# Attention phase: the output-side transfers move from the GpSimd queue to the SP queue, the softmax reciprocal moves to VectorE, the fp16 high part moves to ScalarE, and the stacked Q and K loads are split

A Trainium2 kernel in raw Bass, reviewed for correctness before it was run.

## The reference

~~~python
import numpy as np
import jax
import jax.numpy as jnp
def _softmax(x, axis=-1):
    return jax.nn.softmax(x, axis=axis)
def _gelu(x):
    return jax.nn.gelu(x, approximate=True)
def _silu(x):
    return jax.nn.silu(x)
def _sigmoid(x):
    return jax.nn.sigmoid(x)
def _layernorm(x, axis=-1, eps=1e-05):
    m = jnp.mean(x, axis=axis, keepdims=True)
    v = jnp.var(x, axis=axis, keepdims=True)
    return (x - m) / jnp.sqrt(v + eps)
def _scatter_add(tgt, idx, src, axis=0):
    return tgt.at[idx].add(src)
def _segment_sum(src, seg, n):
    return jax.ops.segment_sum(src, seg, n)
kernel_name = 'mk_flamingo_gated_d1_seqx_r4_4a680b'
def setup_inputs(seed: int=0):
    np.random.seed(seed)
    _w = jnp.asarray
    def _rec_inputs():
        import jax
        import jax.numpy as jnp
        _rk = jax.random.key(seed)
        x = 7.22e-05 + 1 * jax.random.normal(jax.random.fold_in(_rk, 1), (16, 256, 256), jnp.float32)
        _lenS = 256 - jax.random.randint(jax.random.fold_in(_rk, 7), (16,), 0, max(1, 256 // 4) + 1, jnp.int32)
        _lenS2 = 256 - jax.random.randint(jax.random.fold_in(_rk, 8), (16,), 0, max(1, 256 // 4) + 1, jnp.int32)
        _ctx_1024P = jax.random.normal(jax.random.fold_in(_rk, 11), (16, 16, 256), jnp.float32)
        _ctx_1024c = jax.random.dirichlet(jax.random.fold_in(_rk, 511), 0.3 * jnp.ones((16,), jnp.float32), (16, 256))
        _ctx_1024t = jnp.einsum('bsk,bkd->bsd', _ctx_1024c, _ctx_1024P)
        _ctx_1024t = _ctx_1024t * jax.lax.rsqrt(jnp.mean(jnp.square(_ctx_1024t)) + 1e-12) * 0.953939
        ctx_1024 = 4.13588e-05 + 0.999923 * (_ctx_1024t + 0.3 * jax.random.normal(jax.random.fold_in(_rk, 611), (16, 256, 256), jnp.float32))
        _g = jax.random.normal(jax.random.fold_in(_rk, 9001), (2, 1), jnp.float32)
        _g = jnp.sign(_g) * jnp.maximum(jnp.abs(_g), 1.0) + (_g == 0) * 1.0
        g_xattn = _g[0]
        g_ffn = _g[1]
        return (x, ctx_1024, g_xattn, g_ffn)
    x, ctx_1024, g_xattn, g_ffn = _rec_inputs()
    def _L0_xattn_setup():
        import jax, jax.numpy as jnp
        import numpy as np
        EMBED_DIM = 256
        NUM_HEADS = 16
        HEAD_DIM = EMBED_DIM // NUM_HEADS
        key = jax.random.key(seed)
        ks = jax.random.split(key, 11)
        B, S, D = (4, 512, EMBED_DIM)
        scale = 1.0 / np.sqrt(D)
        inp = {'Q': jax.random.normal(ks[0], (B, S, D), jnp.float32), 'K': jax.random.normal(ks[1], (B, S, D), jnp.float32), 'V': jax.random.normal(ks[2], (B, S, D), jnp.float32), 'Wq': jax.random.normal(ks[3], (D, D), jnp.float32) * scale, 'bq': jax.random.normal(ks[4], (D,), jnp.float32) * 0.01, 'Wk': jax.random.normal(ks[5], (D, D), jnp.float32) * scale, 'bk': jax.random.normal(ks[6], (D,), jnp.float32) * 0.01, 'Wv': jax.random.normal(ks[7], (D, D), jnp.float32) * scale, 'bv': jax.random.normal(ks[8], (D,), jnp.float32) * 0.01, 'Wo': jax.random.normal(ks[9], (D, D), jnp.float32) * scale, 'bo': jax.random.normal(ks[10], (D,), jnp.float32) * 0.01}
        return inp
    _L0_xattn_all = _L0_xattn_setup()
    _L0_xattn_in = {k: v for k, v in _L0_xattn_all.items() if k in ('Wq', 'bq', 'Wk', 'bk', 'Wv', 'bv', 'Wo', 'bo')}
    del _L0_xattn_all
    def _L0_ffn_setup():
        import jax, jax.numpy as jnp
        import numpy as np
        BLOCK = 32
        W_BITS = 4
        ACT_BITS = 16
        def act_qdq(x):
            qmax = 2.0 ** (ACT_BITS - 1) - 1.0
            scale = jnp.maximum(jnp.max(jnp.abs(x)) / qmax, 1e-12)
            return jnp.clip(jnp.round(x / scale), -qmax - 1.0, qmax) * scale
        def fixed_qdq_u16(x):
            scale = 1.0 / 65536.0
            return jnp.clip(jnp.round(x / scale), 0.0, 65535.0) * scale
        def lpbq_dequant(w):
            O, I = w.shape
            qmax = 2.0 ** (W_BITS - 1) - 1.0
            wb = w.reshape(O, I // BLOCK, BLOCK)
            s = jnp.maximum(jnp.max(jnp.abs(wb), axis=-1, keepdims=True) / qmax, 1e-12)
            wq = jnp.clip(jnp.round(wb / s), -qmax - 1.0, qmax) * s
            return wq.reshape(O, I)
        key = jax.random.key(seed)
        k1, k2, k3, k4 = jax.random.split(key, 4)
        B, S, H, I = (2, 1024, 256, 768)
        x = jax.random.normal(k1, (B, S, H), jnp.float32)
        w_gate = jax.random.normal(k2, (I, H), jnp.float32) * 0.02
        w_up = jax.random.normal(k3, (I, H), jnp.float32) * 0.02
        w_down = jax.random.normal(k4, (H, I), jnp.float32) * 0.02
        return {'x': x, 'w_gate': w_gate, 'w_up': w_up, 'w_down': w_down}
    _L0_ffn_all = _L0_ffn_setup()
    _L0_ffn_in = {k: v for k, v in _L0_ffn_all.items() if k in ('w_gate', 'w_up', 'w_down')}
    del _L0_ffn_all
    return {'x': x, 'ctx_1024': ctx_1024, 'g_xattn': g_xattn, 'g_ffn': g_ffn, 'L0_xattn_Wq': _L0_xattn_in['Wq'], 'L0_xattn_bq': _L0_xattn_in['bq'], 'L0_xattn_Wk': _L0_xattn_in['Wk'], 'L0_xattn_bk': _L0_xattn_in['bk'], 'L0_xattn_Wv': _L0_xattn_in['Wv'], 'L0_xattn_bv': _L0_xattn_in['bv'], 'L0_xattn_Wo': _L0_xattn_in['Wo'], 'L0_xattn_bo': _L0_xattn_in['bo'], 'L0_ffn_w_gate': _L0_ffn_in['w_gate'], 'L0_ffn_w_up': _L0_ffn_in['w_up'], 'L0_ffn_w_down': _L0_ffn_in['w_down']}
def reference(x, ctx_1024, g_xattn, g_ffn, L0_xattn_Wq, L0_xattn_bq, L0_xattn_Wk, L0_xattn_bk, L0_xattn_Wv, L0_xattn_bv, L0_xattn_Wo, L0_xattn_bo, L0_ffn_w_gate, L0_ffn_w_up, L0_ffn_w_down):
    import jax
    import jax.numpy as jnp
    def _L0_xattn_ref(Q, K, V, Wq, bq, Wk, bk, Wv, bv, Wo, bo):
        import jax, jax.numpy as jnp
        import numpy as np
        EMBED_DIM = 256
        NUM_HEADS = 16
        HEAD_DIM = EMBED_DIM // NUM_HEADS
        B, S, D = Q.shape
        H, Hd = (NUM_HEADS, HEAD_DIM)
        q = Q @ Wq.T + bq
        k = K @ Wk.T + bk
        v = V @ Wv.T + bv
        q = q.reshape(B, S, H, Hd).transpose(0, 2, 1, 3)
        k = k.reshape(B, S, H, Hd).transpose(0, 2, 1, 3)
        v = v.reshape(B, S, H, Hd).transpose(0, 2, 1, 3)
        scores = jnp.einsum('bhqd,bhkd->bhqk', q, k) / jnp.sqrt(jnp.float32(Hd))
        attn = jax.nn.softmax(scores, axis=-1)
        out = jnp.einsum('bhqk,bhkd->bhqd', attn, v)
        out = out.transpose(0, 2, 1, 3).reshape(B, S, D)
        return out @ Wo.T + bo
    def _L0_ffn_ref(x, w_gate, w_up, w_down):
        import jax, jax.numpy as jnp
        import numpy as np
        BLOCK = 32
        W_BITS = 4
        ACT_BITS = 16
        def act_qdq(x):
            qmax = 2.0 ** (ACT_BITS - 1) - 1.0
            scale = jnp.maximum(jnp.max(jnp.abs(x)) / qmax, 1e-12)
            return jnp.clip(jnp.round(x / scale), -qmax - 1.0, qmax) * scale
        def fixed_qdq_u16(x):
            scale = 1.0 / 65536.0
            return jnp.clip(jnp.round(x / scale), 0.0, 65535.0) * scale
        def lpbq_dequant(w):
            O, I = w.shape
            qmax = 2.0 ** (W_BITS - 1) - 1.0
            wb = w.reshape(O, I // BLOCK, BLOCK)
            s = jnp.maximum(jnp.max(jnp.abs(wb), axis=-1, keepdims=True) / qmax, 1e-12)
            wq = jnp.clip(jnp.round(wb / s), -qmax - 1.0, qmax) * s
            return wq.reshape(O, I)
        x = act_qdq(x)
        up = act_qdq(x @ lpbq_dequant(w_up).T)
        gate = act_qdq(x @ lpbq_dequant(w_gate).T)
        sig = fixed_qdq_u16(jax.nn.sigmoid(gate))
        gate = act_qdq(gate * sig)
        o = act_qdq(gate * up)
        return o @ lpbq_dequant(w_down).T
    x = x + jnp.tanh(g_xattn[0]) * _L0_xattn_ref(_layernorm(x, axis=-1), ctx_1024, ctx_1024, L0_xattn_Wq, L0_xattn_bq, L0_xattn_Wk, L0_xattn_bk, L0_xattn_Wv, L0_xattn_bv, L0_xattn_Wo, L0_xattn_bo)
    x = x + jnp.tanh(g_ffn[0]) * _L0_ffn_ref(_layernorm(x, axis=-1), L0_ffn_w_gate, L0_ffn_w_up, L0_ffn_w_down)
    return x
_drawn_inputs = setup_inputs
def setup_inputs(seed=0):
    import zlib
    import numpy as np
    out = dict(_drawn_inputs(seed))
    spreads = {}
    factors = {'L0_xattn_bq': 35.621, 'L0_xattn_bk': 64.0, 'L0_xattn_bv': 8.0, 'L0_xattn_bo': 7.816}
    for name, (base, spread) in spreads.items():
        noise = np.random.default_rng([zlib.crc32(name.encode()), seed]).standard_normal(out[name].shape)
        drawn = base * np.exp(spread * noise) if base else spread * noise
        out[name] = jnp.asarray(drawn.astype(out[name].dtype))
    for name, factor in factors.items():
        out[name] = (out[name] * factor).astype(out[name].dtype)
    return out
~~~

## The kernel before

This version passed the check below.

Parts that the change does not touch are left out, as marked.

~~~python
from contextlib import ExitStack
import concourse.bass as bass
from concourse import mybir
ALU = mybir.AluOpType
ACT = mybir.ActivationFunctionType
AX = mybir.AxisListType
F32 = mybir.dt.float32
F16 = mybir.dt.float16
I16 = mybir.dt.int16
U16 = mybir.dt.uint16
RMAX = bass.bass_isa.ReduceOp.absmax
P = 128
EPS = 1e-5
WS = 16.0
FS = 256.0
MS = 64.0
HD = 16
NH = 16
PAIRS = NH // 2
QMAX = 32767.0
LEVELS = 65536.0
def attention(nc, t, x, ctx, out):
    NB, S, D = x.shape
    KT = S // P
    SPAN = range(-3, NB + 2)
    FIRST = 4
    LAST = FIRST + 3 * ((NB - 3 - FIRST) // 3) - 1
    xv = x.rearrange("b (p t) d -> b p t d", t=KT)
    cv = ctx.rearrange("b (p t) d -> b p t d", t=KT)
    ov = out.rearrange("b (p t) d -> b p t d", t=KT)
    qk_dram = nc.dram_tensor("qk_dram", (3, 4, 2, HD, 4 * KT * S), F16, kind="Internal").ap()
    rec_dram = nc.dram_tensor("rec_dram", (3, 4, 4 * S), F32, kind="Internal").ap()
    with ExitStack() as es:
        def sb(name, shape, dt):
            return es.enter_context(nc.sbuf_tensor(name, shape, dt))
        def pb(name, shape, dt):
            return es.enter_context(nc.psum_tensor(name, shape, dt))
        def sem(name):
            return es.enter_context(nc.semaphore(name))
# ... lines 40 to 46 left out
        bqk = sb("bqk", [P, 2, 2], F32)
        bqk_s = sb("bqk_s", [P, 2, 2], F32)
        bv = sb("bv", [P, D], F32)
        bo = sb("bo", [P, D], F32)
        tbo = sb("tbo", [P, D], F32)
        gx = sb("gx", [P, 1], F32)
        tg = sb("tg", [P, 1], F32)
        tgs = sb("tgs", [P, 1], F32)
        half = sb("half", [P, KT], F32)
        one = sb("one", [P, 32], F32)
        xt = sb("xt", [P, 3, KT, D], F32)
        ct = sb("ct", [P, KT, D], F32)
        xn = sb("xn", [P, KT, D], F32)
        stats = sb("stats", [P, KT, 6], F32)
        mv = sb("mv", [P, KT, 2], F32)
        ve = sb("ve", [P, KT], F32)
        rstd = sb("rstd", [P, KT], F32)
        xh = sb("xh", [P, 2, S], F16)
        xl = sb("xl", [P, 2, S], F16)
        ch = sb("ch", [P, 2, S], F16)
        cl = sb("cl", [P, 2, S], F16)
        qk = sb("qk", [P, 4, 2, S], F16)
        kst = sb("kst", [97, 3, PAIRS, S], F16)
        qst = sb("qst", [97, 3, 2, PAIRS, S], F16)
        vt = sb("vt", [P, 3, KT, NH, 32], F32)
        negm = sb("negm", [P, 3, KT, NH], F32)
        mrow = sb("mrow", [8, 2, S], F16)
        pt = sb("pt", [P, 2, 2, KT, 2, S], F32)
        ot = sb("ot", [P, 3, 4, S], F32)
        den = sb("den", [P, 32], F32)
        rec = sb("rec", [P, 32], F32)
        recb = sb("recb", [P, 4, S], F32)
        at = sb("at", [P, 4, S], F32)
        ah = sb("ah", [P, 4, S], F16)
        al = sb("al", [P, 4, S], F16)
        xr = sb("xr", [P, KT, D], F32)
        xb = sb("xb", [P, KT, D], F32)
        y = sb("y", [P, KT, D], F32)
        stats2 = sb("stats2", [P, KT, 6], F32)
        mv2 = sb("mv2", [P, KT, 2], F32)
        ve2 = sb("ve2", [P, KT], F32)
        rstd2 = sb("rstd2", [P, KT], F32)
        ln = sb("ln", [P, KT, D], F32)
        lmax = sb("lmax", [P, 1], F32)
        s_ps = [pb(f"s_ps{i}", [P, 2, S], F32) for i in range(2)]
# ... lines 92 to 94 left out
        ident_set = sem("ident_set")
        consts_set = sem("consts_set")
        w_loaded = sem("w_loaded")
        wo_loaded = sem("wo_loaded")
# ... lines 99 to 137 left out
        pv_done = sem("pv_done")
        ot_taken = sem("ot_taken")
        den_loaded = sem("den_loaded")
        rec_done = sem("rec_done")
        rec_written = sem("rec_written")
        rec_loaded = sem("rec_loaded")
        at_done = sem("at_done")
        ah_done = sem("ah_done")
        al_done = sem("al_done")
        xr_loaded = sem("xr_loaded")
        xb_done = sem("xb_done")
        o_done = sem("o_done")
        y_done = sem("y_done")
        y_stored = sem("y_stored")
        stats2_done = sem("stats2_done")
        mv2_done = sem("mv2_done")
        ve2_done = sem("ve2_done")
        rstd2_done = sem("rstd2_done")
        ln_done = sem("ln_done")
        ln_stored = sem("ln_stored")
        lmax_tmp = sem("lmax_tmp")
        lmax_done = sem("lmax_done")
        counts = {e.engine: e.alloc_register("count") for e in (nc.gpsimd, nc.sync, nc.scalar, nc.vector)}
        def count(n):
            return max(n, 0) if isinstance(n, int) else n
# ... lines 163 to 168 left out
        def upto(it, k):
            return min(max(it + k + 1, 0), NB) if isinstance(it, int) else it + (k + 1)
        def has(it, k):
            return not isinstance(it, int) or 0 <= it + k < NB
        def iterations(eng, body):
            for it in SPAN:
# ... lines 175 to 184 left out
        def _(sp):
# ... lines 186 to 188 left out
            sp.dma_start(bqk[:, 1, :], t["bk"]).then_inc(b_loaded, 16)
            sp.dma_start(bv[:], t["bv"].rearrange("(o d) -> o d", o=1).broadcast_to((P, D))).then_inc(b_loaded, 16)
            sp.dma_start(bo[:], t["bo"].rearrange("(o d) -> o d", o=1).broadcast_to((P, D))).then_inc(b_loaded, 16)
            sp.dma_start(gx[:], t["gx"].rearrange("(o d) -> o d", o=1).broadcast_to((P, 1))).then_inc(g_loaded, 16)
            sp.wait_ge(wo_zeroed, 1)
            for c in range(4):
                h0 = 8 * (c // 2) + c % 2
                src = t["wo"].rearrange("(h j) n -> j h n", j=HD)[:, h0:h0 + 7:2, :]
                sp.dma_start(wof[32 * c:32 * c + HD, :, :], src).then_inc(wo_loaded, 16)
            sp.wait_ge(consts_set, 5)
            def body(it, b):
                if has(it, 3):
                    sp.wait_ge(xn_ready, held(sp, upto(it, 0)))
                    sp.wait_ge(x_loaded, held(sp, 16 * upto(it, 2)))
                    sp.dma_start(xt[:, b], xv[it + 3]).then_inc(x_loaded, 16)
                if has(it, 0):
                    sp.wait_ge(mh_done, held(sp, 2 * it + 2))
                    for r in range(2):
                        sp.dma_start(qst[96:97, b, r, 4:8, :], mrow[4 * r:4 * r + 4, 1, :]).then_inc(mb_loaded, 16)
                if has(it, 3):
                    sp.wait_ge(ct_done, held(sp, upto(it, 2)))
                    sp.dma_start(ct[:], cv[it + 3]).then_inc(c_loaded, 16)
                if has(it, 2):
                    n = (b + 2) % 3
                    sp.wait_ge(stack_loaded, held(sp, 128 * upto(it, -1)))
                    for i, (ready, written) in enumerate(((qh_done, q_written), (ql_done, q_written), (kh_done, k_written), (kl_done, k_written))):
                        sp.wait_ge(ready, held(sp, upto(it, 2)))
                        sp.dma_start(qk_dram[n, i].rearrange("r j (a c) -> a (r j) c", a=4),
                                     qk[:, i].rearrange("p t q -> p (t q)")).then_inc(written, 16)
                if has(it, 1):
                    sp.wait_ge(mh_done, held(sp, 2 * it + 3))
                    for r in range(2):
                        sp.dma_start(qst[96:97, (b + 1) % 3, r, 0:4, :], mrow[4 * r:4 * r + 4, 0, :]).then_inc(ma_loaded, 16)
                if has(it, 2):
                    sp.wait_ge(q_written, held(sp, 32 * upto(it, 2)))
                    sp.wait_ge(k_written, held(sp, 32 * upto(it, 2)))
                    sp.wait_ge(st_done, held(sp, PAIRS * upto(it, -1)))
                    for r in range(2):
                        lo = 48 * r
                        kd = kst[:, n].rearrange("p j q -> p (j q)")
                        qd = qst[:, n, r].rearrange("p j q -> p (j q)")
                        for dst, row, rows, src in (
                                (kd, lo, 2 * HD, qk_dram[n, 2:4, r]),
                                (kd, lo + 2 * HD, HD, qk_dram[n, 2, r]),
                                (qd, lo, 2 * HD, qk_dram[n, 0:1, r].broadcast_to((2, HD, 4 * KT * S))),
                                (qd, lo + 2 * HD, HD, qk_dram[n, 1, r])):
                            sp.dma_start(dst[row:row + rows], src).then_inc(stack_loaded, 16)
            iterations(nc.sync, body)
        @block.tensor
        def _(pe):
            def split_product(o, lh, ll, rh, rl, last):
                terms = [(l, r, k) for l, r in ((lh, rh), (lh, rl), (ll, rh)) for k in range(last)]
                for n, (l, r, k) in enumerate(terms):
                    mm = nc.tensor.matmul(o, l(k), r(k), start=n == 0, stop=n == len(terms) - 1)
                return mm
            def project(nm, xh_, xl_, done):
                for e in range(2):
                    mm = split_product(misc[:, e, :], lambda k: wh[nm][:, k, e * P:(e + 1) * P],
                                       lambda k: wl[nm][:, k, e * P:(e + 1) * P],
                                       lambda k: xh_[:, k, :], lambda k: xl_[:, k, :], 2)
                mm.then_inc(done, 1)
            def turn(src, done):
                for d in range(2):
                    for tt in range(KT):
                        mm = nc.tensor.transpose(misc[:, d, tt * P:(tt + 1) * P], src[:, tt, d * P:(d + 1) * P], ident[:])
                mm.then_inc(done, 1)
            def turn_max(b, hf):
# ... lines 256 to 259 left out
            def values(bat, b, u):
                pe.wait_ge(exp_done, count(PAIRS * bat + 2 * u + 2))
                if u % 2 == 0:
                    pe.wait_ge(ot_taken, count(2 * bat + u // 2))
                for kt in range(KT):
                    for c in range(4):
                        mm = nc.tensor.matmul(pv_ps[32 * c:32 * c + 32, u % 2, :],
                                              vt[:, b, kt, 8 * (c // 2) + 2 * u + c % 2, :],
                                              pt[:, u % 2, c // 2, kt, c % 2, :],
                                              start=kt == 0, stop=kt == KT - 1)
                mm.then_inc(pv_done, 1)
            pe.wait_ge(ident_set, 2)
            pe.wait_ge(weights_split, 8)
            pe.wait_ge(consts_set, 5)
            def body(it, b):
                for j in range(PAIRS):
                    if j == 0 and has(it, 2):
                        pe.wait_ge(v_taken, upto(it, 1))
                        pe.wait_ge(y_done, upto(it, -2))
                        pe.wait_ge(xn_ready, upto(it, 2))
                        turn(xn, xt_done)
                    if j == 1 and has(it, 0):
                        pe.wait_ge(y_done, upto(it, -2))
                        pe.wait_ge(xl_done, upto(it, 2))
                        pe.wait_ge(max_done, 16 * upto(it, 0))
                        turn_max(b, 1)
                    if j == 2 and has(it, 2):
                        pe.wait_ge(xl_done, upto(it, 2))
                        pe.wait_ge(mh_done, 2 * upto(it, 0))
                        pe.wait_ge(c_loaded, 16 * upto(it, 2))
                        turn(ct, ct_done)
                    if j == 3 and has(it, 2):
                        pe.wait_ge(cl_done, upto(it, 2))
                        project("q", xh, xl, q_done)
                    if j == 4 and has(it, 2):
                        pe.wait_ge(ql_done, upto(it, 2))
                        pe.wait_ge(qh_done, upto(it, 2))
                        project("k", ch, cl, k_done)
                    if j == 5 and has(it, 1):
                        pe.wait_ge(kl_done, upto(it, 2))
                        pe.wait_ge(kh_done, upto(it, 2))
                        pe.wait_ge(mh_done, 2 * upto(it, 0))
                        pe.wait_ge(max_done, count(16 * (it + 1) + 8))
                        turn_max((b + 1) % 3, 0)
                    if j == 6 and has(it, 2):
                        pe.wait_ge(kl_done, upto(it, 2))
                        pe.wait_ge(kh_done, upto(it, 2))
# ... lines 307 to 312 left out
                        mm.then_inc(v_done, 1)
                    if j == 7 and has(it, -1):
                        pe.wait_ge(v_taken, upto(it, 2))
                        pe.wait_ge(mh_done, 2 * upto(it, 0))
                        pe.wait_ge(y_done, upto(it, -2))
                        pe.wait_ge(al_done, upto(it, -1))
                        pe.wait_ge(ah_done, upto(it, -1))
                        for tt in range(KT):
                            mm = split_product(misc[:, tt, :], lambda k: ah[:, k, tt * P:(tt + 1) * P],
                                               lambda k: al[:, k, tt * P:(tt + 1) * P],
                                               lambda k: woh[:, k, :], lambda k: wol[:, k, :], 4)
                        mm.then_inc(o_done, 1)
                    if has(it, 1):
                        n = (b + 1) % 3
                        if j == 0:
                            pe.wait_ge(stack_loaded, 128 * upto(it, 1))
                        for tt in range(KT):
                            pe.wait_ge(max_done, count(16 * (it + 1) + 2 * j + tt - 1))
                            for r in range(2):
                                mm = nc.tensor.matmul(s_ps[tt][:, r, :], qst[0:96, n, r, j, tt * P:(tt + 1) * P],
                                                      kst[0:96, n, j, :], start=True, stop=True)
                            mm.then_inc(s_done, 1)
                    if has(it, 0):
                        if j == 0:
                            pe.wait_ge(ma_loaded, count(32 * it + 32))
                        if j == 4:
                            pe.wait_ge(mb_loaded, count(32 * it + 32))
                        pe.wait_ge(exp_done, count(PAIRS * it + j - 1))
                        for kt in range(KT):
                            mm = nc.tensor.matmul(st_ps[j % 2][:, kt], kst[:, b, j, kt * P:(kt + 1) * P],
                                                  qst[:, b, :, j, :], start=True, stop=True)
                        mm.then_inc(st_done, 1)
                    if j == 0 and has(it, -1):
                        values(it - 1, (b + 2) % 3, 3)
                    if j in (2, 4, 6) and has(it, 0):
                        if j == 2:
                            pe.wait_ge(v_taken, count(it + 1))
# ... lines 350 to 352 left out
        def _(act):
# ... lines 354 to 361 left out
            def take(bat, b, hf):
                act.wait_ge(pv_done, count(4 * bat + 2 * hf + 2))
                act.wait_ge(at_done, count(bat - 2))
                nc.scalar.copy(ot[:, b, 2 * hf:2 * hf + 2, :], pv_ps[:]).then_inc(ot_taken, 1)
            def max_row(bat, hf):
                act.wait_ge(mt_done, count(2 * bat + hf + 1))
# ... lines 368 to 373 left out
            def body(it, b):
                for j in range(PAIRS):
                    if j == 0 and has(it, 2):
                        act.wait_ge(xt_done, upto(it, 2))
                        act.wait_ge(q_done, upto(it, 1))
                        nc.scalar.copy(xh[:], misc[:]).then_inc(xh_done, 1)
                    if j == 1 and has(it, 0):
                        max_row(it, 1)
                    if j == 2 and has(it, 2):
                        act.wait_ge(ct_done, upto(it, 2))
                        act.wait_ge(v_done, upto(it, 1))
                        nc.scalar.copy(ch[:], misc[:]).then_inc(ch_done, 1)
                    if j == 3 and has(it, 2):
                        act.wait_ge(q_done, upto(it, 2))
                        act.wait_ge(q_written, 32 * upto(it, 1))
                        high(0, qh_done)
                    if j == 4 and has(it, 2):
                        act.wait_ge(k_done, upto(it, 2))
                        act.wait_ge(k_written, 32 * upto(it, 1))
                        high(1, kh_done)
                    if j == 5 and has(it, 1):
                        max_row(it + 1, 0)
                    if has(it, 0):
                        act.wait_ge(st_done, count(PAIRS * it + j + 1))
                        act.wait_ge(pv_done, count(4 * it + j // 2 - 1))
                        nc.scalar.activation(pt[:, (j // 2) % 2, j % 2], st_ps[j % 2][:], ACT.Exp,
                                             scale=1.0 / (WS * WS * HD ** 0.5)).then_inc(exp_done, 1)
                    if j == 0 and has(it, -1):
                        take(it - 1, (b + 2) % 3, 1)
                    if j == 4 and has(it, 0):
                        take(it, b, 0)
            iterations(nc.scalar, body)
        @block.vector
        def _(dve):
            nc.vector.memset(half[:], -0.5).then_inc(consts_set, 1)
            nc.vector.memset(one[:], -1.0).then_inc(consts_set, 1)
            nc.vector.memset(lmax[:], 0.0).then_inc(lmax_done, 1)
            nc.vector.memset(wof[:], 0.0).then_inc(wo_zeroed, 1)
            nc.vector.memset(qst[:], 0.0).then_inc(consts_set, 1)
            nc.vector.memset(kst[96:97], MS).then_inc(consts_set, 1)
            dve.wait_ge(b_loaded, 64)
            nc.vector.tensor_scalar(bqk_s[:], bqk[:], WS, None, ALU.mult).then_inc(bias_ready, 1)
            dve.wait_ge(gate_done, 1)
            nc.vector.tensor_scalar(tgs[:], tg[:], 1.0 / WS, None, ALU.mult).then_inc(gate_scaled, 1)
            nc.vector.tensor_scalar(tbo[:], bo[:], tg[:, 0:1], None, ALU.mult).then_inc(gate_scaled, 1)
            dve.wait_ge(weights_split, 4)
            for n in "qkv":
                nc.vector.scalar_tensor_tensor(out=wl[n][:], in0=wf[n][:], scalar=WS, in1=wh[n][:], op0=ALU.mult,
                                               op1=ALU.subtract).then_inc(weights_split, 1)
            nc.vector.scalar_tensor_tensor(out=wol[:], in0=wof[:], scalar=WS, in1=woh[:], op0=ALU.mult,
                                           op1=ALU.subtract).then_inc(weights_split, 1)
            dve.wait_ge(gate_scaled, 2)
            dve.wait_ge(consts_set, 5)
            def low(i, done):
                for e in range(2):
                    op = nc.vector.scalar_tensor_tensor(out=qk[:, 2 * i + 1, e, :], in0=misc[:, e, :],
                                                        scalar=bqk_s[:, i, e:e + 1], in1=qk[:, 2 * i, e, :],
                                                        op0=ALU.add, op1=ALU.subtract)
                op.then_inc(done, 1)
            def body(it, b):
                for j in range(PAIRS):
                    if j == 0 and has(it, 2):
                        dve.wait_ge(xh_done, upto(it, 2))
                        nc.vector.tensor_tensor(xl[:], misc[:], xh[:], ALU.subtract).then_inc(xl_done, 1)
                    if j == 1 and has(it, 3):
                        dve.wait_ge(x_loaded, 16 * upto(it, 3))
                        for tt in range(KT):
                            nc.vector.bn_stats(stats[:, tt, :], xt[:, b, tt, :]).then_inc(stats_done, 1)
                        dve.wait_ge(stats_done, held(dve, KT * upto(it, 3)))
                        for tt in range(KT):
                            nc.vector.bn_aggr(mv[:, tt, :], stats[:, tt, :]).then_inc(mv_done, 1)
                    if j == 1 and has(it, -2):
                        dve.wait_ge(rstd2_done, upto(it, -2))
                        dve.wait_ge(ln_stored, 16 * upto(it, -3))
                        for tt in range(KT):
                            nc.vector.tensor_scalar(ln[:, tt, :], y[:, tt, :], mv2[:, tt, 0:1], rstd2[:, tt:tt + 1],
                                                    ALU.subtract, ALU.mult).then_inc(ln_done, 1)
                        dve.wait_ge(ln_done, KT * upto(it, -2))
                        nc.vector.tensor_reduce(t["lnmax"][:], ln[:], AX.XY, ALU.max,
                                                apply_absolute_value=True).then_inc(lmax_tmp, 1)
                        dve.wait_ge(lmax_tmp, upto(it, -2))
                        dve.wait_ge(lmax_done, upto(it, -2))
                        nc.vector.tensor_tensor(lmax[:], lmax[:], t["lnmax"][:], ALU.max).then_inc(lmax_done, 1)
                    if j == 2 and has(it, 2):
                        dve.wait_ge(ch_done, upto(it, 2))
                        nc.vector.tensor_tensor(cl[:], misc[:], ch[:], ALU.subtract).then_inc(cl_done, 1)
                    if j == 3 and has(it, 2):
                        dve.wait_ge(qh_done, upto(it, 2))
                        low(0, ql_done)
                    if j == 4 and has(it, 2):
                        dve.wait_ge(kh_done, upto(it, 2))
                        low(1, kl_done)
                    if j == 4 and has(it, 3):
                        dve.wait_ge(rstd_done, upto(it, 3))
                        dve.wait_ge(xt_done, upto(it, 2))
# ... lines 469 to 471 left out
                        op.then_inc(xn_ready, 1)
                    if j == 6 and has(it, 2):
                        dve.wait_ge(v_done, upto(it, 2))
                        dve.wait_ge(pv_done, 4 * upto(it, -1))
                        for tt in range(KT):
                            op = nc.vector.scalar_tensor_tensor(
                                out=vt[:, (b + 2) % 3, tt, :, 0:HD], in0=misc[:, tt, :].rearrange("p (h j) -> p h j", j=HD),
                                scalar=1.0 / WS, in1=bv[:].rearrange("p (h j) -> p h j", j=HD), op0=ALU.mult, op1=ALU.add)
                        op.then_inc(v_taken, 1)
                    if j == 7 and has(it, -1):
                        dve.wait_ge(o_done, upto(it, -1))
                        dve.wait_ge(xb_done, upto(it, -1))
                        dve.wait_ge(y_stored, 16 * upto(it, -2))
                        dve.wait_ge(ln_done, KT * upto(it, -2))
                        nc.vector.scalar_tensor_tensor(out=y[:], in0=misc[:], scalar=tgs[:, 0:1], in1=xb[:],
                                                       op0=ALU.mult, op1=ALU.add).then_inc(y_done, 1)
                        dve.wait_ge(y_done, upto(it, -1))
                        for tt in range(KT):
                            nc.vector.bn_stats(stats2[:, tt, :], y[:, tt, :]).then_inc(stats2_done, 1)
                        dve.wait_ge(stats2_done, held(dve, KT * upto(it, -1)))
                        for tt in range(KT):
                            nc.vector.bn_aggr(mv2[:, tt, :], stats2[:, tt, :]).then_inc(mv2_done, 1)
                    if has(it, 1):
                        for tt in range(KT):
                            dve.wait_ge(s_done, count(16 * (it + 1) + 2 * j + tt + 1))
                            lo = 8 * (j // 4) + j % 4
                            nc.vector.tensor_reduce(negm[:, (b + 1) % 3, tt, lo:lo + 5:4], s_ps[tt][:], AX.X, ALU.max,
                                                    negate=True).then_inc(max_done, 1)
            iterations(nc.vector, body)
        @block.gpsimd
        def _(pool):
            nc.gpsimd.memset(ident[:], 0.0).then_inc(ident_set, 1)
            pool.wait_ge(ident_set, 1)
            nc.gpsimd.affine_select(out=ident[:], in_=ident[:], compare_op=ALU.not_equal, fill=1.0, base=0,
                                    pattern=[[-1, P]], channel_multiplier=1).then_inc(ident_set, 1)
            nc.gpsimd.memset(vt[:, :, :, :, HD:32], 0.0).then_inc(ident_set, 1)
            pool.wait_ge(ident_set, 3)
            nc.gpsimd.memset(vt[:, :, :, :, HD:HD + 1], 1.0).then_inc(consts_set, 1)
            pool.wait_ge(consts_set, 5)
            pool.wait_ge(gate_scaled, 2)
            def root(var, eps_out, out_, first, second, batches):
                nc.gpsimd.tensor_scalar(eps_out[:], var, EPS, 1.0, ALU.add, ALU.mult).then_inc(first, 1)
                pool.wait_ge(first, held(pool, batches))
                nc.gpsimd.tensor_tensor(out_[:], eps_out[:], half[:], ALU.pow).then_inc(second, 1)
            def body(it, b):
                n = (b + 2) % 3
                if has(it, -1):
                    pool.wait_ge(xb_done, held(pool, upto(it, -2)))
                    pool.dma_start(xr[:], xv[it - 1]).then_inc(xr_loaded, 16)
                if has(it, 3):
                    pool.wait_ge(mv_done, held(pool, KT * upto(it, 3)))
                    root(mv[:, :, 1], ve, rstd, ve_done, rstd_done, upto(it, 3))
                if has(it, -2):
                    pool.wait_ge(ln_done, held(pool, KT * upto(it, -2)))
                    pool.dma_start(t["lnall"][:, it - 2, :], ln[:].rearrange("p t d -> p (t d)")).then_inc(ln_stored, 16)
                if has(it, -1):
                    pool.wait_ge(ot_taken, held(pool, 2 * upto(it, -1)))
                    pool.dma_start(den[:], ot[HD:P:32, n].rearrange("p u q -> p (u q)")).then_inc(den_loaded, 16)
                    pool.wait_ge(den_loaded, held(pool, 16 * upto(it, -1)))
                    pool.wait_ge(rec_written, held(pool, 16 * upto(it, -2)))
                    nc.gpsimd.tensor_tensor(rec[:], den[:], one[:], ALU.pow).then_inc(rec_done, 1)
                    pool.wait_ge(rec_done, held(pool, upto(it, -1)))
                    pool.dma_start(rec_dram[n].rearrange("c (g w) -> (c g) w", w=32), rec[:]).then_inc(rec_written, 16)
                    pool.wait_ge(rec_written, held(pool, 16 * upto(it, -1)))
                    pool.wait_ge(at_done, held(pool, upto(it, -2)))
                    pool.dma_start(recb[:].rearrange("p u q -> p (u q)"),
                                   rec_dram[n].rearrange("c (o w) -> c o w", o=1).broadcast_to((4, 32, 4 * S))
                                   ).then_inc(rec_loaded, 16)
                    pool.wait_ge(xr_loaded, held(pool, 16 * upto(it, -1)))
                    pool.wait_ge(y_done, held(pool, upto(it, -2)))
                    nc.gpsimd.tensor_tensor(xb[:], xr[:], tbo[:].rearrange("p (o d) -> p o d", o=1).broadcast_to((P, KT, D)),
                                            ALU.add).then_inc(xb_done, 1)
                    pool.wait_ge(rec_loaded, held(pool, 16 * upto(it, -1)))
                    nc.gpsimd.tensor_tensor(at[:], ot[:, n], recb[:], ALU.mult).then_inc(at_done, 1)
                    pool.wait_ge(at_done, held(pool, upto(it, -1)))
                    pool.wait_ge(o_done, held(pool, upto(it, -2)))
                    nc.gpsimd.tensor_copy(ah[:], at[:]).then_inc(ah_done, 1)
                    pool.wait_ge(ah_done, held(pool, upto(it, -1)))
                    nc.gpsimd.tensor_tensor(al[:], at[:], ah[:], ALU.subtract).then_inc(al_done, 1)
                    pool.wait_ge(y_done, held(pool, upto(it, -1)))
                    pool.dma_start(ov[it - 1], y[:]).then_inc(y_stored, 16)
                    pool.wait_ge(mv2_done, held(pool, KT * upto(it, -1)))
                    root(mv2[:, :, 1], ve2, rstd2, ve2_done, rstd2_done, upto(it, -1))
            iterations(nc.gpsimd, body)
            pool.wait_ge(y_stored, 16 * NB)
            pool.wait_ge(ln_stored, 16 * NB)
            pool.wait_ge(lmax_done, NB + 1)
            nc.gpsimd.partition_all_reduce(t["lmaxall"][:], lmax[:], P, RMAX).then_inc(lmax_tmp, 1)
            pool.wait_ge(lmax_tmp, NB + 1)
def feed_forward(nc, t, out):
    NB, S, D = out.shape
    F = t["w_gate"].shape[0]
    KT = S // P
    DT = D // P
    FT = F // P
    CB = 2
    CW = CB * S
    NC = NB // CB
    PR = FT // 2
    NBLK = D // 32
    ov = out.rearrange("b (p t) d -> b p t d", t=KT)
    with ExitStack() as es:
        def sb(name, shape, dt):
            return es.enter_context(nc.sbuf_tensor(name, shape, dt))
        def sem(name):
            return es.enter_context(nc.semaphore(name))
# ... lines 578 to 586 left out
        ps = es.enter_context(nc.psum_tensor("pairs", [P, 4, 2, CW], F32))
# ... lines 588 to 639 left out
        with ExitStack() as ws:
            def wb(name, shape, dt):
                return ws.enter_context(nc.sbuf_tensor(name, shape, dt))
            NW = FT * D
# ... lines 644 to 652 left out
            def _(sp):
# ... lines 654 to 656 left out
                sp.dma_start(wn[:, 2].rearrange("p (o f) -> p o f", f=F),
                             t["w_down"].rearrange("(o p) f -> p o f", p=P)).then_inc(wn_loaded, 16)
                sp.dma_start(gx[:], t["gf"].rearrange("(o d) -> o d", o=1).broadcast_to((P, 1))).then_inc(gf_loaded, 16)
            @block.gpsimd
            def _(pool):
                nc.gpsimd.memset(ident[:], 0.0).then_inc(id_set, 1)
                pool.wait_ge(id_set, 1)
                nc.gpsimd.affine_select(out=ident[:], in_=ident[:], compare_op=ALU.not_equal, fill=1.0, base=0,
                                        pattern=[[-1, P]], channel_multiplier=1).then_inc(id_set, 1)
            @block.vector
            def _(dve):
                nc.vector.tensor_scalar(col(SX), t["lmaxall"][:], 1.0 / QMAX, 1e-12, ALU.mult, ALU.max).then_inc(chain, 1)
                dve.wait_ge(chain, 1)
                nc.vector.reciprocal(col(KX), col(SX)).then_inc(chain, 1)
                dve.wait_ge(chain, 2)
                for h in range(4):
# ... lines 673 to 682 left out
                dve.wait_ge(blk_scaled, 1)
                nc.vector.reciprocal(bi[:], bs[:]).then_inc(blk_inv, 1)
                dve.wait_ge(blk_inv, 1)
                nc.vector.tensor_scalar(bs[:], bs[:], FS, None, ALU.mult).then_inc(blk_scaled, 1)
# ... lines 687 to 707 left out
            def _(act):
                act.wait_ge(gf_loaded, 16)
                nc.scalar.activation(col(TG), gx[:], ACT.Tanh).then_inc(gf_tanh, 1)
                for i in range(3):
                    act.wait_ge(w_real, i + 1)
                    nc.scalar.copy(wq2[:, 0, i], wn[:, i]).then_inc(w_high, 1)
                for c in range(NC):
                    act.wait_ge(xt_turned, c + 1)
                    nc.scalar.copy(xq[:, 0, c], ps[:, c % 2, 0].bitcast(I16).rearrange("p (d w) -> p d w", d=DT)
                                   ).then_inc(xt_high, 1)
                for k in range(12):
# ... lines 719 to 723 left out
                    else:
                        dst = wdt[:, r // 2, 3 * (r % 2):3 * (r % 2) + 3].rearrange("p f d -> p (f d)")
                    nc.scalar.copy(dst, bank).then_inc(w_kept, 1)
            @block.tensor
            def _(pe):
                pe.wait_ge(id_set, 2)
                for c in range(NC):
                    pe.wait_ge(x_int, c * CB // (NB // 4) + 1)
                    pe.wait_ge(xt_low, max(c - 1, 0))
                    bank = ps[:, c % 2, 0].bitcast(F16)
# ... lines 734 to 753 left out
        with ExitStack() as ws:
            def wb(name, shape, dt):
                return ws.enter_context(nc.sbuf_tensor(name, shape, dt))
# ... lines 757 to 806 left out
            def _(act):
                def keep(c, d):
                    for p in range(PR):
                        act.wait_ge(g_done, held(act, PR * c + p + 1))
                        nc.scalar.copy(gb[:, c, 2 * p:2 * p + 2, :], ps[:, p]).then_inc(g_kept, 1)
                act.sem_inc(g_kept, PR)
                act.sem_inc(qu_done, PR)
# ... lines 814 to 913 left out
            def _(pool):
                for i in range(4):
                    pool.wait_ge(g_max, held(pool, NC + 1 + i))
                    nc.gpsimd.partition_all_reduce(vmax[:, i, 1:2], vmax[:, i, 0:1], P, RMAX).then_inc(all_max, 1)
                def body(c, d):
                    pool.wait_ge(z_stored[d], held(pool, 8 * CB * (c - d) + 16))
# ... lines 920 to 923 left out
            def _(sp):
# ... lines 925 to 932 left out
                for d in range(2):
                    sp.wait_ge(z_stored[d], held(sp, 16 * NB // 2 + 16))
def build(nc, a, out):
    NB, S, D = out.shape
    with ExitStack() as es:
        a["lnall"] = es.enter_context(nc.sbuf_tensor("lnall", [P, NB, S // P * D], F32))
        a["lnmax"] = es.enter_context(nc.sbuf_tensor("lnmax", [P, 1], F32))
        a["lmaxall"] = es.enter_context(nc.sbuf_tensor("lmaxall", [P, 1], F32))
        attention(nc, a, a["x"], a["ctx"], out)
        feed_forward(nc, a, out)
def kernel(x, ctx_1024, g_xattn, g_ffn, L0_xattn_Wq, L0_xattn_bq, L0_xattn_Wk, L0_xattn_bk, L0_xattn_Wv, L0_xattn_bv,
# ... lines 944 to 958 left out
    for name, a in arrays.items():
        a = np.ascontiguousarray(a)
        feed["in_" + name] = a
        aps[name] = nc.dram_tensor("in_" + name, a.shape, mybir.dt.from_np(a.dtype), kind="ExternalInput").ap()
    out = nc.dram_tensor("out_0", x.shape, F32, kind="ExternalOutput").ap()
# ... lines 964 to 967 left out
~~~

## The change

The change takes work off GpSimd, which carried a long serial chain per batch. The loads of `xr`, `den` and `recb` and the stores of `rec`, `ln` and `y` now go out on the SP queue. The reciprocal of the softmax sums becomes a VectorE `reciprocal`, and the fp16 high part `ah` is made by a ScalarE copy. The `y` store and the second layernorm root move one iteration later, and the stacked Q loads no longer wait for K to be in DRAM.

~~~diff
--- before.py
+++ after.py
@@ -52,9 +52,8 @@
         gx = sb("gx", [P, 1], F32)
         tg = sb("tg", [P, 1], F32)
         tgs = sb("tgs", [P, 1], F32)
         half = sb("half", [P, KT], F32)
-        one = sb("one", [P, 32], F32)
         xt = sb("xt", [P, 3, KT, D], F32)
         ct = sb("ct", [P, KT, D], F32)
         xn = sb("xn", [P, KT, D], F32)
         stats = sb("stats", [P, KT, 6], F32)
@@ -194,47 +193,72 @@
             for c in range(4):
                 h0 = 8 * (c // 2) + c % 2
                 src = t["wo"].rearrange("(h j) n -> j h n", j=HD)[:, h0:h0 + 7:2, :]
                 sp.dma_start(wof[32 * c:32 * c + HD, :, :], src).then_inc(wo_loaded, 16)
-            sp.wait_ge(consts_set, 5)
+            sp.wait_ge(consts_set, 4)
             def body(it, b):
+                n = (b + 2) % 3
+                if has(it, -2):
+                    sp.wait_ge(y_done, held(sp, upto(it, -2)))
+                    sp.dma_start(ov[it - 2], y[:]).then_inc(y_stored, 16)
+                if has(it, -1):
+                    sp.wait_ge(xb_done, held(sp, upto(it, -2)))
+                    sp.dma_start(xr[:], xv[it - 1]).then_inc(xr_loaded, 16)
                 if has(it, 3):
                     sp.wait_ge(xn_ready, held(sp, upto(it, 0)))
                     sp.wait_ge(x_loaded, held(sp, 16 * upto(it, 2)))
                     sp.dma_start(xt[:, b], xv[it + 3]).then_inc(x_loaded, 16)
+                if has(it, -1):
+                    sp.wait_ge(ot_taken, held(sp, 2 * upto(it, -1)))
+                    sp.wait_ge(rec_done, held(sp, upto(it, -2)))
+                    sp.dma_start(den[:], ot[HD:P:32, n].rearrange("p u q -> p (u q)")).then_inc(den_loaded, 16)
                 if has(it, 0):
                     sp.wait_ge(mh_done, held(sp, 2 * it + 2))
                     for r in range(2):
                         sp.dma_start(qst[96:97, b, r, 4:8, :], mrow[4 * r:4 * r + 4, 1, :]).then_inc(mb_loaded, 16)
+                if has(it, -1):
+                    sp.wait_ge(rec_done, held(sp, upto(it, -1)))
+                    sp.dma_start(rec_dram[n].rearrange("c (g w) -> (c g) w", w=32), rec[:]).then_inc(rec_written, 16)
+                if has(it, -2):
+                    sp.wait_ge(ln_done, held(sp, KT * upto(it, -2)))
+                    sp.dma_start(t["lnall"][:, it - 2, :], ln[:].rearrange("p t d -> p (t d)")).then_inc(ln_stored, 16)
                 if has(it, 3):
                     sp.wait_ge(ct_done, held(sp, upto(it, 2)))
                     sp.dma_start(ct[:], cv[it + 3]).then_inc(c_loaded, 16)
+                if has(it, -1):
+                    sp.wait_ge(rec_written, held(sp, 16 * upto(it, -1)))
+                    sp.wait_ge(at_done, held(sp, upto(it, -2)))
+                    sp.dma_start(recb[:].rearrange("p u q -> p (u q)"),
+                                 rec_dram[n].rearrange("c (o w) -> c o w", o=1).broadcast_to((4, 32, 4 * S))
+                                 ).then_inc(rec_loaded, 16)
+                kd = kst[:, n].rearrange("p j q -> p (j q)")
+                qd = [qst[:, n, r].rearrange("p j q -> p (j q)") for r in range(2)]
                 if has(it, 2):
-                    n = (b + 2) % 3
                     sp.wait_ge(stack_loaded, held(sp, 128 * upto(it, -1)))
                     for i, (ready, written) in enumerate(((qh_done, q_written), (ql_done, q_written), (kh_done, k_written), (kl_done, k_written))):
                         sp.wait_ge(ready, held(sp, upto(it, 2)))
                         sp.dma_start(qk_dram[n, i].rearrange("r j (a c) -> a (r j) c", a=4),
                                      qk[:, i].rearrange("p t q -> p (t q)")).then_inc(written, 16)
+                    sp.wait_ge(st_done, held(sp, PAIRS * upto(it, -1)))
+                    sp.wait_ge(q_written, held(sp, 32 * upto(it, 2)))
+                    for r in range(2):
+                        lo = 48 * r
+                        sp.dma_start(qd[r][lo:lo + 2 * HD], qk_dram[n, 0:1, r].broadcast_to((2, HD, 4 * KT * S))
+                                     ).then_inc(stack_loaded, 16)
+                        sp.dma_start(qd[r][lo + 2 * HD:lo + 3 * HD], qk_dram[n, 1, r]).then_inc(stack_loaded, 16)
                 if has(it, 1):
                     sp.wait_ge(mh_done, held(sp, 2 * it + 3))
                     for r in range(2):
                         sp.dma_start(qst[96:97, (b + 1) % 3, r, 0:4, :], mrow[4 * r:4 * r + 4, 0, :]).then_inc(ma_loaded, 16)
                 if has(it, 2):
-                    sp.wait_ge(q_written, held(sp, 32 * upto(it, 2)))
                     sp.wait_ge(k_written, held(sp, 32 * upto(it, 2)))
-                    sp.wait_ge(st_done, held(sp, PAIRS * upto(it, -1)))
                     for r in range(2):
                         lo = 48 * r
-                        kd = kst[:, n].rearrange("p j q -> p (j q)")
-                        qd = qst[:, n, r].rearrange("p j q -> p (j q)")
-                        for dst, row, rows, src in (
-                                (kd, lo, 2 * HD, qk_dram[n, 2:4, r]),
-                                (kd, lo + 2 * HD, HD, qk_dram[n, 2, r]),
-                                (qd, lo, 2 * HD, qk_dram[n, 0:1, r].broadcast_to((2, HD, 4 * KT * S))),
-                                (qd, lo + 2 * HD, HD, qk_dram[n, 1, r])):
-                            sp.dma_start(dst[row:row + rows], src).then_inc(stack_loaded, 16)
+                        sp.dma_start(kd[lo:lo + 2 * HD], qk_dram[n, 2:4, r]).then_inc(stack_loaded, 16)
+                        sp.dma_start(kd[lo + 2 * HD:lo + 3 * HD], qk_dram[n, 2, r]).then_inc(stack_loaded, 16)
             iterations(nc.sync, body)
+            sp.wait_ge(y_stored, 16 * NB)
+            sp.wait_ge(ln_stored, 16 * NB)
         @block.tensor
         def _(pe):
             def split_product(o, lh, ll, rh, rl, last):
                 terms = [(l, r, k) for l, r in ((lh, rh), (lh, rl), (ll, rh)) for k in range(last)]
@@ -269,9 +293,9 @@
                                               start=kt == 0, stop=kt == KT - 1)
                 mm.then_inc(pv_done, 1)
             pe.wait_ge(ident_set, 2)
             pe.wait_ge(weights_split, 8)
-            pe.wait_ge(consts_set, 5)
+            pe.wait_ge(consts_set, 4)
             def body(it, b):
                 for j in range(PAIRS):
                     if j == 0 and has(it, 2):
                         pe.wait_ge(v_taken, upto(it, 1))
@@ -392,8 +416,12 @@
                         act.wait_ge(k_written, 32 * upto(it, 1))
                         high(1, kh_done)
                     if j == 5 and has(it, 1):
                         max_row(it + 1, 0)
+                    if j == 6 and has(it, -1):
+                        act.wait_ge(at_done, upto(it, -1))
+                        act.wait_ge(o_done, upto(it, -2))
+                        nc.scalar.copy(ah[:], at[:]).then_inc(ah_done, 1)
                     if has(it, 0):
                         act.wait_ge(st_done, count(PAIRS * it + j + 1))
                         act.wait_ge(pv_done, count(4 * it + j // 2 - 1))
                         nc.scalar.activation(pt[:, (j // 2) % 2, j % 2], st_ps[j % 2][:], ACT.Exp,
@@ -405,9 +433,8 @@
             iterations(nc.scalar, body)
         @block.vector
         def _(dve):
             nc.vector.memset(half[:], -0.5).then_inc(consts_set, 1)
-            nc.vector.memset(one[:], -1.0).then_inc(consts_set, 1)
             nc.vector.memset(lmax[:], 0.0).then_inc(lmax_done, 1)
             nc.vector.memset(wof[:], 0.0).then_inc(wo_zeroed, 1)
             nc.vector.memset(qst[:], 0.0).then_inc(consts_set, 1)
             nc.vector.memset(kst[96:97], MS).then_inc(consts_set, 1)
@@ -422,9 +449,9 @@
                                                op1=ALU.subtract).then_inc(weights_split, 1)
             nc.vector.scalar_tensor_tensor(out=wol[:], in0=wof[:], scalar=WS, in1=woh[:], op0=ALU.mult,
                                            op1=ALU.subtract).then_inc(weights_split, 1)
             dve.wait_ge(gate_scaled, 2)
-            dve.wait_ge(consts_set, 5)
+            dve.wait_ge(consts_set, 4)
             def low(i, done):
                 for e in range(2):
                     op = nc.vector.scalar_tensor_tensor(out=qk[:, 2 * i + 1, e, :], in0=misc[:, e, :],
                                                         scalar=bqk_s[:, i, e:e + 1], in1=qk[:, 2 * i, e, :],
@@ -453,8 +480,12 @@
                                                 apply_absolute_value=True).then_inc(lmax_tmp, 1)
                         dve.wait_ge(lmax_tmp, upto(it, -2))
                         dve.wait_ge(lmax_done, upto(it, -2))
                         nc.vector.tensor_tensor(lmax[:], lmax[:], t["lnmax"][:], ALU.max).then_inc(lmax_done, 1)
+                    if j == 2 and has(it, -1):
+                        dve.wait_ge(den_loaded, 16 * upto(it, -1))
+                        dve.wait_ge(rec_written, 16 * upto(it, -2))
+                        nc.vector.reciprocal(rec[:], den[:]).then_inc(rec_done, 1)
                     if j == 2 and has(it, 2):
                         dve.wait_ge(ch_done, upto(it, 2))
                         nc.vector.tensor_tensor(cl[:], misc[:], ch[:], ALU.subtract).then_inc(cl_done, 1)
                     if j == 3 and has(it, 2):
@@ -506,56 +537,34 @@
                                     pattern=[[-1, P]], channel_multiplier=1).then_inc(ident_set, 1)
             nc.gpsimd.memset(vt[:, :, :, :, HD:32], 0.0).then_inc(ident_set, 1)
             pool.wait_ge(ident_set, 3)
             nc.gpsimd.memset(vt[:, :, :, :, HD:HD + 1], 1.0).then_inc(consts_set, 1)
-            pool.wait_ge(consts_set, 5)
+            pool.wait_ge(consts_set, 4)
             pool.wait_ge(gate_scaled, 2)
             def root(var, eps_out, out_, first, second, batches):
                 nc.gpsimd.tensor_scalar(eps_out[:], var, EPS, 1.0, ALU.add, ALU.mult).then_inc(first, 1)
                 pool.wait_ge(first, held(pool, batches))
                 nc.gpsimd.tensor_tensor(out_[:], eps_out[:], half[:], ALU.pow).then_inc(second, 1)
             def body(it, b):
                 n = (b + 2) % 3
-                if has(it, -1):
-                    pool.wait_ge(xb_done, held(pool, upto(it, -2)))
-                    pool.dma_start(xr[:], xv[it - 1]).then_inc(xr_loaded, 16)
+                if has(it, -2):
+                    pool.wait_ge(mv2_done, held(pool, KT * upto(it, -2)))
+                    root(mv2[:, :, 1], ve2, rstd2, ve2_done, rstd2_done, upto(it, -2))
                 if has(it, 3):
                     pool.wait_ge(mv_done, held(pool, KT * upto(it, 3)))
                     root(mv[:, :, 1], ve, rstd, ve_done, rstd_done, upto(it, 3))
-                if has(it, -2):
-                    pool.wait_ge(ln_done, held(pool, KT * upto(it, -2)))
-                    pool.dma_start(t["lnall"][:, it - 2, :], ln[:].rearrange("p t d -> p (t d)")).then_inc(ln_stored, 16)
                 if has(it, -1):
-                    pool.wait_ge(ot_taken, held(pool, 2 * upto(it, -1)))
-                    pool.dma_start(den[:], ot[HD:P:32, n].rearrange("p u q -> p (u q)")).then_inc(den_loaded, 16)
-                    pool.wait_ge(den_loaded, held(pool, 16 * upto(it, -1)))
-                    pool.wait_ge(rec_written, held(pool, 16 * upto(it, -2)))
-                    nc.gpsimd.tensor_tensor(rec[:], den[:], one[:], ALU.pow).then_inc(rec_done, 1)
-                    pool.wait_ge(rec_done, held(pool, upto(it, -1)))
-                    pool.dma_start(rec_dram[n].rearrange("c (g w) -> (c g) w", w=32), rec[:]).then_inc(rec_written, 16)
-                    pool.wait_ge(rec_written, held(pool, 16 * upto(it, -1)))
-                    pool.wait_ge(at_done, held(pool, upto(it, -2)))
-                    pool.dma_start(recb[:].rearrange("p u q -> p (u q)"),
-                                   rec_dram[n].rearrange("c (o w) -> c o w", o=1).broadcast_to((4, 32, 4 * S))
-                                   ).then_inc(rec_loaded, 16)
                     pool.wait_ge(xr_loaded, held(pool, 16 * upto(it, -1)))
                     pool.wait_ge(y_done, held(pool, upto(it, -2)))
                     nc.gpsimd.tensor_tensor(xb[:], xr[:], tbo[:].rearrange("p (o d) -> p o d", o=1).broadcast_to((P, KT, D)),
                                             ALU.add).then_inc(xb_done, 1)
                     pool.wait_ge(rec_loaded, held(pool, 16 * upto(it, -1)))
+                    pool.wait_ge(al_done, held(pool, upto(it, -2)))
                     nc.gpsimd.tensor_tensor(at[:], ot[:, n], recb[:], ALU.mult).then_inc(at_done, 1)
-                    pool.wait_ge(at_done, held(pool, upto(it, -1)))
+                    pool.wait_ge(ah_done, held(pool, upto(it, -1)))
                     pool.wait_ge(o_done, held(pool, upto(it, -2)))
-                    nc.gpsimd.tensor_copy(ah[:], at[:]).then_inc(ah_done, 1)
-                    pool.wait_ge(ah_done, held(pool, upto(it, -1)))
                     nc.gpsimd.tensor_tensor(al[:], at[:], ah[:], ALU.subtract).then_inc(al_done, 1)
-                    pool.wait_ge(y_done, held(pool, upto(it, -1)))
-                    pool.dma_start(ov[it - 1], y[:]).then_inc(y_stored, 16)
-                    pool.wait_ge(mv2_done, held(pool, KT * upto(it, -1)))
-                    root(mv2[:, :, 1], ve2, rstd2, ve2_done, rstd2_done, upto(it, -1))
             iterations(nc.gpsimd, body)
-            pool.wait_ge(y_stored, 16 * NB)
-            pool.wait_ge(ln_stored, 16 * NB)
             pool.wait_ge(lmax_done, NB + 1)
             nc.gpsimd.partition_all_reduce(t["lmaxall"][:], lmax[:], P, RMAX).then_inc(lmax_tmp, 1)
             pool.wait_ge(lmax_tmp, NB + 1)
 def feed_forward(nc, t, out):
~~~

## The check

The check is the build for the chip, then a run in the instruction-level simulator with its race detector on. The run must end, and the outputs must be finite and agree with the reference within bounds. The ways it can end:

A. it passes
B. a data race: two accesses to the same memory (SBUF, PSUM or DRAM) that nothing orders, a PSUM bank conflict among them
C. a semaphore race: a wait that different increments can meet, or an increment or clear that is not ordered with a wait and can change what the wait sees
D. deadlock or hang: instructions wait on each other for ever, whether the build finds the cycle, the simulator stops, or the run times out
E. NaN or inf turns up in an output or on the way
F. wrong values: finite, but they differ from the reference by more than the check allows
G. a read of memory that was never written or still holds another tile's data, or an access out of bounds
H. the build refuses the kernel: no space, an operand or instruction that the hardware rules do not allow, or a check of the builder such as low-precision accumulation
I. the chip stops the program with an error

## The review, before the run

Notation: in iteration `it`, output work belongs to batch it-1, the layernorm tail to batch it-2 and projections to batch it+2. `upto(it, k)` counts batches through it+k. The slot `n = (b + 2) % 3` serves both it-1 and it+2.

**Deadlock, the main risk, since SP is now one long in-order list.**
- The `y` store needs `y_done` from VectorE j=7 of it-1. The `xr` load needs `xb_done` from GpSimd of it-1.
- `den` needs `ot_taken` = 2·it, raised by ScalarE's `take` at j=0. The mb rows need ScalarE j=1.
- The `rec` store needs the reciprocal at VectorE j=2, and the `ln` store needs VectorE j=1. The `ct` load needs TensorE j=2. `recb` needs `at_done` from it-1.
- The Q/K writes follow j=3 and j=4, and ma follows j=5.
- VectorE j=1 needs `x_loaded`, issued before `den`, and `rstd2_done`, now first in GpSimd's body. GpSimd's root needs only `mv2_done` from it-1.
- ScalarE j=6 waits on `at_done`. That chain goes back through `rec_loaded` to TensorE j=2 and VectorE j=2, never to ScalarE j≥6 or TensorE j=7. TensorE j=6 needs exponentials only through j=5. No cycle.

**Ends of the span.** At it=16, batch 15 gets `den`, `rec`, `at`, `ah`, `al` and `y`. At it=17, `has(it, -2)` holds: `y[15]` is stored, root2 runs and `ln` is stored. SP then waits for 256 on `y_stored` and `ln_stored`. The first trips clamp to 0.

**Buffers.**
- `den`: SP waits `rec_done` ≥ it-1 before overwriting. VectorE waits `den_loaded` ≥ 16·it.
- `rec`: VectorE waits `rec_written` ≥ 16·(it-1). SP waits `rec_done` ≥ it.
- `rec_dram[n]`: the store of it follows SP's `at_done` wait of it-1, so the read three batches back is over. The reload waits `rec_written`.
- `recb`: overwritten after `at_done` ≥ it-1.
- `at`: the new `al_done` wait covers GpSimd's last reader. The preceding `al` had waited `ah_done`, so ScalarE's read is covered too.
- `ah`: ScalarE waits `o_done` ≥ it-1, and TensorE had waited `al_done` before it, so both old readers are finished. The dropped `at_done` wait before `al` is implied by `ah_done`.
- `y`: VectorE waits `y_stored` ≥ 16·(it-1), exactly what SP's first store of the iteration gives.
- `mv2`, `rstd2`: `rstd2_done` at j=1 precedes the next `bn_aggr` at j=7. `mv2_done` follows the `ln_done` wait, so GpSimd cannot overwrite `rstd2` early.
- `ot`: reuse waits `at_done`, which follows the `den` read through `rec` and `recb`.

**Stacked loads.** Four Q and four K transfers still make 64 + 64 = 128. `st_done` is waited before either half. `q_written` precedes the Q loads and `k_written` the K loads. TensorE passes its 128·(it+2) wait before producing the Q that allows the next increments.

**Semaphores.** `consts_set` is now half, `qst`, `kst` and `vt`, which is 4, and every visible wait says 4. Each moved DMA semaphore has one queue. The previous transfer on it is known complete before the next is issued, through the consumer's wait.

**Layouts and numerics.** The moved DMA expressions are the same, except that the `y` store now indexes `ov[it - 2]`. SP already issues differently shaped, broadcast and dynamically indexed transfers. `den` is a sum of exponentials, hence positive, so `reciprocal` replaces the power of -1 safely. `ah` is still a rounding of `at`, and `al` carries the remainder. No moved operation touches PSUM.

**Least trust.** SP now has four dynamically addressed transfers per body and three bodies in the loop, with `t["lnall"][:, it - 2, :]` a dynamic SBUF destination new to this queue. Its waits use `held`, but the new ScalarE and VectorE waits do not. Some of their expressions already occur on those engines. A register shortage or a `consts_set` wait of 5 in an unseen line would break it; nothing visible points to either.

Chances: A 0.86, B 0.04, C 0.02, D 0.03, E 0.005, F 0.015, G 0.005, H 0.02, I 0.005.

Forecast: A

## The result

The version passed the check.

## Which parts matter

Each of these was run through the same check:

- the change without its part at lines 218 to 273 (from `if has(it, 1):`) of the kernel before: deadlocked ("DeadlockException: Deadlock detected! / simulate(): machine quiescent with 23 timeline(s) still parked — deadlock: /   core 0 I-3088: parked on SemWait { wait: SyncWait { sync_type: semaphore, id: 118, ant_name: Some("xt_done"), wait_mode: sem_ge_imm, wait_value: Some(1), wait_reg: None }, receive_overhead_ns: 4 }")

## Why

**The `consts_set` count, the only place an extra run reaches.** With `one` gone, four increments remain. VectorE gives three, with the memsets of `half`, `qst` and `kst[96:97]`. GpSimd gives one, with the memset of `vt[:, :, :, :, HD:HD + 1]`. All four waits shown, on SP, TensorE, VectorE and GpSimd, now ask for 4.

The run with lines 218 to 273 left as before keeps `pe.wait_ge(consts_set, 5)` at line 273, while `one` stays removed. In code order, TensorE meets that wait in its preamble, before `body` and so before `turn(xn, xt_done)`. ScalarE meets `act.wait_ge(xt_done, upto(it, 2))` at j=0, first at it=-2, where the value is min(max(-2+2+1, 0), 16) = 1. TensorE waits for a fifth increment that nothing makes, and ScalarE waits for the first `xt_done`. The tool names a wait on `xt_done` for 1. VectorE's own `xt_done` wait in that trip, at j=4, lies behind its j=0 wait on `xh_done`, which ScalarE must raise.

That run stops before any steady trip. It tests neither the split stack loads nor the final waits on SP, which lie in the same range. The rest below stands on the pass and on the code.

**SP as one in-order list.** Each wait needs only work that comes earlier than its dependents. `recb` needs the `rec` store, which needs VectorE j=2. The `ct` load between them needs TensorE j=2. GpSimd then makes `at`, and ScalarE copies `ah` at j=6. TensorE needs `al_done` only at j=7. Had the `ah` copy stood after the Exp of j=7, ScalarE would first wait for the j=7 `st_done`. TensorE raises that only after its j=7 wait on `al_done`, which needs `ah`. That would be a cycle (not run).

**The second root's place in GpSimd.** It opens the body with `pool.wait_ge(mv2_done, held(pool, KT * upto(it, -2)))`, which the previous trip satisfies. VectorE needs `rstd2_done` at j=1, before its reciprocal at j=2. With this root, still for batch it-2, at the end of the body, GpSimd would wait on `rec_loaded` first. That needs the reciprocal, which stands behind VectorE's j=1 wait (not run).

**Buffers used again.**
- `y`: VectorE's `dve.wait_ge(y_stored, 16 * upto(it, -2))` matches SP's first store in the same trip.
- `den`: `sp.wait_ge(rec_done, held(sp, upto(it, -2)))` holds the next load until the reciprocal has read.
- `rec`: `dve.wait_ge(rec_written, 16 * upto(it, -2))` holds the next write until the store has read.
- `ah`: ScalarE waits `o_done` through batch it-2, and TensorE waited `al_done` before raising it, so both old readers are done.
- `at`: the added `al_done` wait covers the old readers. `y_done` through it-2, waited earlier in that body, already implies it through `o_done` and `al_done`.

**Stack loads.** Four Q and four K transfers of 16 give 128 per batch, as `128 * upto(it, 1)` expects. `st_done` is waited before the Q half, `q_written` before Q and `k_written` before K. With the Q half issued ahead of `q_written`, it could read `qk_dram` before the data landed (not run).

**End of the span.** At it=17 `has(it, -2)` holds, so batch 15's `y` and `ln` are stored; 16 batches give 256 on each semaphore.

The evidence does not settle which added waits are necessary, nor whether the change is faster.

## On a chip

The DMA page of the Trainium skill says transfers from SP and GpSimd run on the same 16 engines, so the pass leaves open how much time the move saves on a chip. Whether VectorE's `reciprocal` gives the same bits there as in the simulator is also open; nothing shown tests it.

## The review in hindsight

The forecast of A was right. The deciding step was following SP's list in order and finding no path from `at_done` back to ScalarE j≥6 or TensorE j=7 of the same trip. Counting `consts_set` as half, `qst`, `kst` and `vt` also mattered: the review said that a leftover wait of 5 would break the kernel, and the run that kept 5 on TensorE deadlocked.

One detail was wrong. It says SP has "four dynamically addressed transfers per body". The code has five: `ov[it - 2]`, `xv[it - 1]`, `xv[it + 3]`, `cv[it + 3]` and `t["lnall"][:, it - 2, :]`. That figure supported its worry about registers, which the passing build closed. Its line on `at` is right that the new `al_done` wait covers the old readers; it leaves out that the earlier `y_done` wait in that body already implies it.

## What to carry to other kernels

When a constant or its memset is removed, recount the increments of the setup semaphore and change the wait on every engine. One engine left on the old count stopped this kernel, and the tool's message, as printed, named a different semaphore, one that engine would have raised later. So from a parked wait, go to the engine that should increment it and read that engine's waits from the top.
